# A change to a kernel

A Trainium2 kernel in raw Bass. Each change is traced through the code before it is run; then its result is given, and at the end why.

## The inputs

The reference program's inputs, by name, type and shape:

~~~text
x: float32 [2, 512, 144]
cond_1152: float32 [2, 144]
L0_cond_W_qkv: float32 [144, 432]
L0_cond_b_qkv: float32 [432]
L0_cond_W_proj: float32 [144, 144]
L0_cond_b_proj: float32 [144]
L0_cond_W_fc1: float32 [144, 576]
L0_cond_b_fc1: float32 [576]
L0_cond_W_fc2: float32 [576, 144]
L0_cond_b_fc2: float32 [144]
L0_cond_W_ada: float32 [144, 864]
L0_cond_b_ada: float32 [864]
L1_cond_g1: float32 [1]
L1_cond_g2: float32 [1]
L1_cond_qkv_w: float32 [432, 144]
L1_cond_qkv_b: float32 [432]
L1_cond_qg: float32 [1]
L1_cond_kg: float32 [1]
L1_cond_proj_w: float32 [144, 144]
L1_cond_proj_b: float32 [144]
L1_cond_fc1_w: float32 [576, 144]
L1_cond_fc1_b: float32 [576]
L1_cond_fc2_w: float32 [144, 576]
L1_cond_fc2_b: float32 [144]
L1_cond_ada_w: float32 [864, 144]
L1_cond_ada_b: float32 [864]
L2_cond_w_adaln: float32 [144, 864]
L2_cond_b_adaln: float32 [864]
L2_cond_w_qkv: float32 [144, 432]
L2_cond_b_qkv: float32 [432]
L2_cond_w_proj: float32 [144, 144]
L2_cond_b_proj: float32 [144]
L2_cond_w_gate: float32 [144, 4]
L2_cond_w1: float32 [4, 144, 576]
L2_cond_b1: float32 [4, 576]
L2_cond_w2: float32 [4, 576, 144]
L2_cond_b2: float32 [4, 144]
L3_cond_w_mod: float32 [144, 864]
L3_cond_b_mod: float32 [864]
L3_cond_w_qkv: float32 [144, 432]
L3_cond_b_qkv: float32 [432]
L3_cond_g_q: float32 [9]
L3_cond_g_k: float32 [9]
L3_cond_w_proj: float32 [144, 144]
L3_cond_b_proj: float32 [144]
L3_cond_w1: float32 [144, 576]
L3_cond_b1: float32 [576]
L3_cond_w2: float32 [576, 144]
L3_cond_b2: float32 [144]
~~~

## The kernel

This version passes the check below. Parts that the changes do not touch are left out, as marked.

~~~python
import math
from contextlib import ExitStack
import concourse.bass as bass
from concourse import mybir
ALU = mybir.AluOpType
ACT = mybir.ActivationFunctionType
AX = mybir.AxisListType
F32 = mybir.dt.float32
BF16 = mybir.dt.bfloat16
I32 = mybir.dt.int32
P = 128
B, L, C = 2, 512, 144
H, HD = 16, 9
TAIL = C - P
ONE = TAIL
FF = 4 * C
FC = -(-FF // P)
FR = FF - (FC - 1) * P
NT = L // P
NK = L // P
G = 4
NG = H // G
NE = 4
SPLIT = 3
BLOCK = 32
MROW = SPLIT * BLOCK
KW = (SPLIT - 1) * HD + BLOCK
OC = 32
STEPS = G * NK
LAYERS = 4
PHASES = LAYERS * B
JOBS = PHASES + 2
LN_EPS = 1e-6
TINY = 1e-24
GELU_CUBE = 0.044715
GELU_SCALE = (2 / math.pi) ** 0.5
FAR = 32.0
ROOT_GUESS = float(0x5F3759DF)
NORMED = (1, 3)
SHIFT1, SCALE1, SHIFT2, SCALE2 = range(4)
ADA = {SHIFT1: 0, SCALE1: 1, SHIFT2: 3, SCALE2: 4}
GATES = (2, 5)
def has_post(j):
    return j >= 2
def has_pre(j):
    return j < PHASES
def post_layer(j):
    return (j - 2) // 2
def pre_layer(j):
    return j // 2
def is_moe(j):
    return has_post(j) and post_layer(j) == 2
def normed(j):
    return has_pre(j) and pre_layer(j) in NORMED
def start_of(job, j, t):
    return j == job and isinstance(t, int) and t == 0
def experts(j):
    return (NE if is_moe(j) else 1) if has_post(j) else 0
class Steps:
    def __init__(self, sem, per):
        self.sem, self.per = sem, per
    def upto(self, j, t, k):
        return sum(NT * int(self.per(i)) for i in range(j)) + t * int(self.per(j)) + k
class Count:
    def __init__(self):
        self.base, self.n = 0, 0
    def loop(self, i, first, per):
        self.start, self.per = self.base + self.n, per
        self.base, self.n = self.start + (i - first) * per, 0
    def end_loop(self, count):
        assert self.n == self.per, f"counts in the loop's body: {self.n}"
        self.base, self.n = self.start + count * self.per, 0
    def value(self):
        return self.base + self.n
class Chain(Count):
    def __init__(self, eng, sem):
        super().__init__()
        self.eng, self.sem = eng, sem
    def __call__(self, ins):
        self.n += 1
        ins.then_inc(self.sem, 1)
        self.eng.wait_ge(self.sem, self.value())
def build(nc, a, out):
    with ExitStack() as ctx:
        def sb(name, shape, dt=F32):
            return ctx.enter_context(nc.sbuf_tensor(name, shape, dt))
        def sem(name):
            return ctx.enter_context(nc.semaphore(name))
        ps = ctx.enter_context(nc.psum_tensor("ps", [P, 8, 512], F32))
# ... lines 90 to 92 left out
        X = sb("X", [P, B * NT * C])
# ... lines 94 to 120 left out
        qk = sb("qk", [P, 2 * H, HD])
        sq = sb("sq", [P, 2 * H, HD])
        rest = sb("rest", [P, 2 * H, HD])
        q_parts = sb("q_parts", [P, H, BLOCK], BF16)
        k_parts = sb("k_parts", [P, H, KW], BF16)
        hsum = sb("hsum", [P, 2 * H])
        hvar = sb("hvar", [P, 2 * H])
# ... lines 128 to 159 left out
        W = [wset[0], wset[1], wset[2], wset[0]]
# ... lines 161 to 211 left out
        def unit(p, u):
            return p * NG + u
# ... lines 214 to 236 left out
        v_stored = Steps(sem("v_stored"), has_pre)
        qk_squared = Steps(sem("qk_squared"), lambda j: has_pre(j) and pre_layer(j) == 1)
        qk_ready = Steps(sem("qk_ready"), normed)
        high_ready = Steps(sem("high_ready"), has_pre)
        parts_ready = Steps(sem("parts_ready"), has_pre)
# ... lines 242 to 267 left out
        def rows_of(rows, j, t, g):
            n = (j % B) * H + g * G
            return rows[0:MROW].rearrange("p (n l) -> p n l", l=L)[:, n:n + G, bass.ds(t * P, P)]
        hidden = ps[:].rearrange("p n f -> p (n f)")[:, D0 * 512 + 3 * P:(D1 + 1) * 512]
        flat_bend = bend[:].rearrange("p c q -> p (c q)")
        def group_of(m, p, u):
            n = (p % B) * NT
            return m[:].rearrange("p (t h d) -> p t h d", t=B * NT, d=HD)[:, n:n + NT, bass.ds(u * G, G), :]
        @block.sync
        def _(sp):
            n_small = [0]
            def rows(dst, src, s):
                sp.dma_start(dst, src).then_inc(s, 16)
            sp.dma_start(X[:].rearrange("p (t c) -> p t c", c=C),
                         a["x"].rearrange("b (t p) c -> p (b t) c", p=P)).then_inc(x_in, 16)
# ... lines 283 to 298 left out
            def flat(name):
                return a[name].rearrange("(o n) -> o n", o=1)
            def load(l, qkv, bqkv, proj, bproj, w1=None, b1=None, w2=None, b2=None):
                w, s = W[l], w_in[l]
                rows(w["qkv"][:], a[qkv][0:P], s)
# ... lines 304 to 356 left out
        SCALED = (1, 2, 3, 4)
        W_LOADS = [16 * 12, 16 * 4, 16 * (6 + 2 + 3 + NE + 2), 16 * 12]
        RAW_LOADS = 16 * 10
        ADA_LOADS = 16 * (2 * 3 + LAYERS)
        def misc_uses(j, A, M, N, D, R):
            return A + (G - 1) * M + N + D * experts(j) + 2 * NG * R
        def attended(p):
            n = 1
            for i in range(-1, p + 1):
                R = has_pre(i + 1)
                n += sum(misc_uses(i + 1, i >= 0, i >= 0 and s < NG - 1, i >= 0 and s > 0, True, R and s > 0)
                         for s in range(NG))
                if i < p:
                    n += misc_uses(i + 1, False, R, i >= 0, False, R)
            return n
        def slots(eng, slot, count=None, per=None):
            def loop(p, last, parts):
                with eng.Fori(1, last + 1) as s:
                    if count:
                        count.loop(s, 1, per(p + 1, *parts))
                    slot(p, p + 1, s, *parts)
                if count:
                    count.end_loop(last)
            slot(-1, 0, 0, False, False, False, True, False)
            loop(-1, NG - 1, (False, False, False, True, True))
            slot(-1, 0, NG, False, True, False, False, True)
            for p in range(PHASES):
                R = has_pre(p + 1)
                slot(p, p + 1, 0, True, True, False, True, False)
                loop(p, NG - 2, (True, True, True, True, R))
                slot(p, p + 1, NG - 1, True, False, True, True, R)
                slot(p, p + 1, NG, False, R, True, False, R)
            slot(PHASES, JOBS - 1, 0, False, False, False, True, False)
            loop(PHASES, NG - 1, (False, False, False, True, False))
        X2, O, QKV, CENTRE, PROJ, HIGH, SUM, SPLIT_QK, XN1, X1 = 0, 1, 2, 3, 3, 4, 4, 5, 6, 7
        FC1, INNER, OUTER, FC2 = 8, 1, 2, 3
        ROWS = (6, 7, 8, 9, 10, 11, 12, 13)
        VALUES, TURN = 1, 3
        TURNOVER_ROWS = (6, 7, 9, 11, 13, 15, 17, 19)
        TURNOVER_MAX = 8
        def fc1_at(e):
            return FC1 + e * FC2
        def added_at(j):
            return fc1_at(experts(j)) if has_post(j) else 1
        def length(j, s, M, D, R):
            n = STEPS + (TURNOVER_MAX if is_turnover(s) else 0)
            if not M and is_turnover(s):
                n = TURN + 1
            return max(n, added_at(j) + 2 if D else 0)
        def is_turnover(s):
            return isinstance(s, int) and s == NG
        def of_maxima(p, s):
            return (p + 1, 0, TURNOVER_MAX) if is_turnover(s) else (p, s + 1, 0)
        def rows_at(n, s):
            table = TURNOVER_ROWS if is_turnover(s) else ROWS
            return table.index(n) if n in table else None
        @block.tensor
        def _(pe):
            pe.wait_ge(ident_made, 1)
            pe.wait_ge(raw_in, RAW_LOADS)
            for n, (src, dst) in enumerate(turns):
                if n >= 8:
                    pe.wait_ge(turn_sbuf, n - 7)
                k, m = src.shape[0], src.shape[1]
                pe.transpose(ps[0:m, n % 8, 0:k], src, ident[0:k, 0:k]).then_inc(turn_psum, 1)
            pe.wait_ge(turn_sbuf, len(turns))
            pe.wait_ge(ada_in, ADA_LOADS)
# ... lines 424 to 446 left out
            def use_misc():
                pe.wait_ge(misc_free, misc.value() + 1)
                misc.n += 1
            def score_keys(p, u, n, rows_stored):
                kt, h = divmod(n, G)
                if kt == 0 and h == G - 1:
                    pe.wait_ge(misc_free, rows_stored + 2)
                pe.wait_ge(exp_done, unit(p, u) * STEPS + n + 1)
                head = ((p % B) * H + u * G + h) * L
                pe.matmul(ps[:, KEYB + n % 2], k_rows[:, bass.ds(head + kt * P, P)],
                          q_rows[:, bass.ds(head, L)], start=True, stop=True).then_inc(key_scores, 1)
            def score_queries(p, u, n):
                h, qt = divmod(n, NT)
                pe.wait_ge(max_taken, unit(p, u) * STEPS + n + 1)
                head = ((p % B) * H + u * G + h) * L
                pe.matmul(ps[:, MAXB + n % 2], q_rows[0:MROW, bass.ds(head + qt * P, P)],
                          k_rows[0:MROW, bass.ds(head, L)], start=True, stop=True).then_inc(max_scores, 1)
            def turn_max(p, s, h):
                pe.wait_ge(max_split, unit(p, s) * G + h + 1)
                use_misc()
                for qt in range(NT):
                    last = pe.matmul(ps[MROW:MROW + 2, MISC, qt * P:(qt + 1) * P], mx_parts[:, h, qt, :],
                                     identb[:], start=True, stop=True)
                last.then_inc(max_rows, 1)
            def values(p, u, kt):
                pe.wait_ge(exp_done, unit(p, u) * STEPS + (kt + 1) * G + 2)
                if kt == 0:
                    pe.wait_ge(v_staged, unit(p, u) + 1)
                    pe.wait_ge(attn_t_ready, unit(p, u) + 1)
                for h in range(G):
                    last = pe.matmul(ps[OC * h:OC * (h + 1), OUTB], v_unit[:, kt, h, :], probs[:, kt, h, :],
                                     start=(kt == 0), stop=(kt == NK - 1))
                if kt == NK - 1:
                    last.then_inc(pv_done, 1)
            def turn_attn(p, u):
                pe.wait_ge(attn_t_ready, unit(p, u) + 2)
                use_misc()
                for qt in range(NT):
                    last = pe.transpose(ps[:, MISC, qt * P:(qt + 1) * P], attn_t[:, qt * P:(qt + 1) * P], ident[:])
                last.then_inc(attn_psum, 1)
            def turn_x(j, t, k):
                pe.wait_ge(x_normed.sem, x_normed.upto(j, t, k))
                pe.transpose(ps[:, D0, 0:P], xn[:, 0:P], ident[:])
                pe.transpose(ps[0:TAIL, D0, P:2 * P], xn[:, P:C], ident[:]).then_inc(xT_psum.sem, 1)
            def post(n, j, t):
                l = post_layer(j)
                if n == O:
                    pe.wait_ge(hT_ready.sem, hT_ready.upto(j, t, 0))
                    if not start_of(2, j, t):
                        pe.wait_ge(hid_ready.sem, hid_ready.upto(j, t, 0))
                    pe.wait_ge(o_staged.sem, o_staged.upto(j, t, 1))
                    pe.transpose(ps[:, D0, 0:P], o_tile[:, 0:P], ident[:])
                    pe.transpose(ps[0:TAIL, D0, P:2 * P], o_tile[:, P:C], ident[:]).then_inc(oT_psum.sem, 1)
                if n == PROJ:
                    if isinstance(t, int) and t == 0 and j % 2 == 0:
                        pe.wait_ge(w_in[l], W_LOADS[l])
                        pe.wait_ge(weights_scaled, SCALED[l])
                    pe.wait_ge(oT_ready.sem, oT_ready.upto(j, t, 1))
                    w = W[l]
                    pe.matmul(ps[:, D0, 0:C], oT[:], w["proj"][:], start=True, stop=False)
                    pe.matmul(ps[:, D0, 0:C], oT_tail[:], w["proj_tail"][:],
                              start=False, stop=True).then_inc(proj_psum.sem, 1)
                if n == X1:
                    turn_x(j, t, 1)
                if n == FC1:
                    pe.wait_ge(hT_ready.sem, hT_ready.upto(j, t, 1))
                    pe.wait_ge(parts_ready.sem, parts_ready.upto(j, t, 0))
                    if is_moe(j):
                        pe.matmul(ps[:, D0, 0:NE], hT[:], w_gate[:], start=True, stop=False)
                        pe.matmul(ps[:, D0, 0:NE], hT_tail[:], w_gate_tail[:],
                                  start=False, stop=True).then_inc(logits_psum.sem, 1)
                        pe.wait_ge(logits_read.sem, logits_read.upto(j, t, 1))
                for e in range(experts(j) + 1):
                    if n == fc1_at(e):
                        if e:
                            pe.wait_ge(hid_ready.sem, hid_ready.upto(j, t, e))
                        if e < experts(j):
                            fc1(j, t, e)
                        if e:
                            fc2(j, t, e - 1)
            def pre(n, j, t):
                l = pre_layer(j)
                if n == X2:
                    turn_x(j, t, 1 + has_post(j))
                if n == QKV:
                    if isinstance(t, int) and t == 0 and j % 2 == 0:
                        pe.wait_ge(w_in[l], W_LOADS[l])
                        pe.wait_ge(weights_scaled, SCALED[l])
                    pe.wait_ge(hT_ready.sem, hT_ready.upto(j, t, 1 + has_post(j)))
                    if not has_post(j) and not start_of(0, j, t):
                        pe.wait_ge(parts_ready.sem, parts_ready.upto(j, t, 0))
                    w = W[l]
                    pe.matmul(ps[:, D1, 0:3 * C], hT[:], w["qkv"][:], start=True, stop=False)
                    pe.matmul(ps[:, D1, 0:3 * C], hT_tail[:], w["qkv_tail"][:],
                              start=False, stop=True).then_inc(qkv_psum.sem, 1)
            def turn_rows(j, t, i):
                if i == 0:
                    pe.wait_ge(parts_ready.sem, parts_ready.upto(j, t, 1))
                use_misc()
                g, parts, step = i // 2, k_parts if i % 2 else q_parts, HD if i % 2 else 0
                for h in range(G):
                    for r in range(SPLIT):
                        last = pe.matmul(ps[r * BLOCK:(r + 1) * BLOCK, MISC, h * P:(h + 1) * P],
                                         parts[:, g * G + h, r * step:r * step + BLOCK], identb[:],
                                         start=True, stop=True)
                last.then_inc(rows_psum.sem, 1)
# ... lines 553 to 561 left out
            def fc2(j, t, e):
                w = W[post_layer(j)]
                use_misc()
                for c in range(FC):
                    last = pe.matmul(ps[:, MISC, 0:C], hid[:, (c + 1) % FC, :], w["w2"][:, e, c, :],
                                     start=(c == 0), stop=(c == FC - 1))
                last.then_inc(mlp_psum.sem, 1)
            def slot(p, j, s, A, M, N, D, R):
                rows_stored = misc.value()
                mp, mg, m0 = of_maxima(p, s)
                for n in range(length(j, s, M, D, R)):
                    m = n - m0
                    if A and n < STEPS:
                        score_keys(p, s, n, rows_stored)
                    if M and 0 <= m < STEPS:
                        if is_turnover(s) and m == 0:
                            pe.wait_ge(misc_free, misc.value() + 1)
                        score_queries(mp, mg, m)
                    if A and n == 0:
                        turn_max(p, s, G - 1)
                    if A and n % G == 1 and G < n < STEPS:
                        values(p, s, n // G - 1)
                    if M and m % NT == 1 and NT < m < STEPS:
                        turn_max(mp, mg, m // NT - 1)
                    if N and n == VALUES:
                        values(p, s - 1, NK - 1)
                    if N and n == TURN:
                        turn_attn(p, s - 1)
                    if R and rows_at(n, s) is not None:
                        turn_rows(j, s - 1, rows_at(n, s))
                    if R:
                        pre(n, j, s - 1)
                    if D and has_post(j):
                        post(n, j, s)
            slots(pe, slot, misc, misc_uses)
        @block.scalar
        def _(act):
            act.wait_ge(c_in, 32)
            act.wait_ge(tail_set, 1)
            act.activation(sT[:], cT[:], ACT.Exp, scale=-1.0)
            act.activation(sT_tail[0:TAIL], cT_tail[0:TAIL], ACT.Exp, scale=-1.0).then_inc(silu_exp, 1)
            for n, (l, g, b) in enumerate(gate_list):
                act.wait_ge(gates_psum, n + 1)
                act.activation(gate[:, l, g, b], ps[:, 2 + n % 6, 0:C],
                               ACT.Tanh if l == 1 else ACT.Copy).then_inc(gates_ready, 1)
            act.wait_ge(mods_ready, 1)
            act.wait_ge(presets, 1)
            def exps(p, u, n):
                act.wait_ge(key_scores, unit(p, u) * STEPS + n + 1)
                act.activation(probs[:, n // G, n % G], ps[:, KEYB + n % 2], ACT.Exp).then_inc(exp_done, 1)
            def store_max(p, s, h):
                act.wait_ge(max_rows, unit(p, s) * G + h + 1)
                head = ((p % B) * H + s * G + h) * L
                act.activation(q_rows[MROW:MROW + 2, bass.ds(head, L)], ps[MROW:MROW + 2, MISC],
                               ACT.Copy).then_inc(misc_free, 1)
            def modulate(j, t, k, l, first):
                b = j % B
                act.wait_ge(xT_psum.sem, xT_psum.upto(j, t, k))
                act.activation(hT[:], ps[:, D0, 0:P], ACT.Identity,
                               bias=mod[:, l, first, b:b + 1], scale=mod[:, l, first + 1, b:b + 1])
                act.activation(hT_tail[0:TAIL], ps[0:TAIL, D0, P:2 * P], ACT.Identity,
                               bias=mod_tail[0:TAIL, l, first, b:b + 1],
                               scale=mod_tail[0:TAIL, l, first + 1, b:b + 1]).then_inc(hT_ready.sem, 1)
            def square_hidden(j, t, e):
                act.wait_ge(hid_psum.sem, hid_psum.upto(j, t, e + 1))
                act.activation(flat_bend, hidden, ACT.Square, scale=GELU_CUBE ** 0.5).then_inc(hid_squared.sem, 1)
            def tanh_hidden(j, t, e):
                act.wait_ge(hid_inner.sem, hid_inner.upto(j, t, e + 1))
                act.activation(flat_bend, flat_bend, ACT.Tanh, scale=GELU_SCALE).then_inc(hid_tanh.sem, 1)
            def post(n, j, t):
                if n == O:
                    act.wait_ge(oT_psum.sem, oT_psum.upto(j, t, 1))
                    act.activation(oT[:], ps[:, D0, 0:P], ACT.Copy)
                    act.activation(oT_tail[0:TAIL], ps[0:TAIL, D0, P:2 * P], ACT.Copy).then_inc(oT_ready.sem, 1)
                if n == X1:
                    modulate(j, t, 1, post_layer(j), SHIFT2)
                if n == FC1 and is_moe(j):
                    act.wait_ge(top_ready.sem, top_ready.upto(j, t, 1))
                    act.activation(gex[:], lg[:], ACT.Exp, bias=neg_top[:]).then_inc(gate_exp.sem, 1)
                for e in range(experts(j)):
                    if n == fc1_at(e):
                        square_hidden(j, t, e)
                    if n == fc1_at(e) + INNER:
                        tanh_hidden(j, t, e)
            def pre(n, j, t):
                l = pre_layer(j)
                if n == X2:
                    modulate(j, t, 1 + has_post(j), l, SHIFT1)
                if n == QKV:
                    act.wait_ge(qkv_psum.sem, qkv_psum.upto(j, t, 1))
                    act.activation(v_all[:, bass.ds(((j % B) * NT + t) * C, C)], ps[:, D1, 2 * C:3 * C],
                                   ACT.Copy).then_inc(v_stored.sem, 1)
                    if l == 1:
                        act.activation(sq[:], ps[:, D1, 0:2 * C].rearrange("p (h d) -> p h d", d=HD),
                                       ACT.Square).then_inc(qk_squared.sem, 1)
                if n == (HIGH if normed(j) else QKV):
                    src = ps[:, D1, 0:2 * C].rearrange("p (h d) -> p h d", d=HD)
                    if normed(j):
                        act.wait_ge(qk_ready.sem, qk_ready.upto(j, t, 1))
                        src = qk[:]
                    act.activation(q_parts[:, :, 0:HD], src[:, 0:H], ACT.Copy)
                    act.activation(k_parts[:, :, 0:HD], src[:, H:2 * H], ACT.Copy).then_inc(high_ready.sem, 1)
            def store_q(j, t, g):
                act.wait_ge(rows_psum.sem, rows_psum.upto(j, t, 2 * g + 1))
                act.activation(rows_of(q_rows, j, t, g), ps[0:MROW, MISC].rearrange("p (h q) -> p h q", h=G),
                               ACT.Copy).then_inc(misc_free, 1)
            def slot(p, j, s, A, M, N, D, R):
                mp, mg, m0 = of_maxima(p, s)
                for n in range(length(j, s, M, D, R)):
                    m = n - m0
                    if A and n < STEPS:
                        exps(p, s, n)
                    if A and n == 0:
                        store_max(p, s, G - 1)
                    if M and m % NT == 1 and NT < m < STEPS:
                        store_max(mp, mg, m // NT - 1)
                    if N and n == VALUES:
                        act.wait_ge(pv_done, unit(p, s - 1) + 2)
                        act.activation(attn_t[:], ps[:, OUTB], ACT.Copy).then_inc(attn_t_ready, 1)
                    if R and rows_at(n, s) in (0, 2, 4, 6):
                        store_q(j, s - 1, rows_at(n, s) // 2)
                    if R:
                        pre(n, j, s - 1)
                    if D and has_post(j):
                        post(n, j, s)
            slots(act, slot)
        @block.vector
        def _(dve):
            link = Chain(dve, vchain)
            def scale_weights(l):
                w = W[l]
                if l not in NORMED:
                    for m in (w["qkv"][:, 0:C], w["qkv_tail"][0:ONE + 1, 0:C]):
                        dve.tensor_scalar(m, m, HD ** -0.5, None, ALU.mult)
                m = w["w2"][:, :, 0:FC - 1]
                dve.tensor_scalar(m, m, 0.5, None, ALU.mult)
                m = w["w2"][0:FR, :, FC - 1]
                dve.tensor_scalar(m, m, 0.5, None, ALU.mult)
                m = w["w2"][FR:FR + 1, :, FC - 1]
                dve.tensor_scalar(m, m, 0.5 / FAR, None, ALU.mult).then_inc(weights_scaled, 1)
            for w in wset:
                for name in ("qkv_tail", "proj_tail", "w1_tail"):
                    if name in w and (w is not wset[2] or name != "w1_tail"):
                        dve.memset(w[name][:], 0.0)
            for w in W[0], W[1], W[2]:
                dve.memset(w["w2"][FR:P, :, FC - 1], 0.0)
            dve.memset(w_gate_tail[:], 0.0).then_inc(rows_cleared, 1)
            dve.memset(q_parts[:], 0.0)
            dve.memset(k_parts[:], 0.0)
            dve.memset(oT_tail[:], 1.0)
            dve.memset(hT_tail[:], 1.0)
# ... lines 713 to 716 left out
            dve.memset(hid[:], 0.0).then_inc(presets, 1)
            dve.memset(rest[:], 0.0).then_inc(misc_free, 1)
            dve.memset(mx[:], 0.0).then_inc(exp_done, 1)
            dve.memset(st[:], 0.0).then_inc(exp_done, 1)
# ... lines 721 to 759 left out
            def maxima(p, s, n):
                h, qt = divmod(n, NT)
                dve.wait_ge(max_scores, unit(p, s) * STEPS + n + 1)
                dve.tensor_reduce(mx[:, h, qt:qt + 1], ps[:, MAXB + n % 2], AX.X, ALU.max).then_inc(max_taken, 1)
            def split_max(p, s, h):
                dve.wait_ge(max_taken, unit(p, s) * STEPS + (h + 1) * NT + 2)
                link(dve.tensor_copy(mx_parts[:, h, :, 0], mx[:, h]))
                dve.tensor_tensor(mx_parts[:, h, :, 1], mx[:, h], mx_parts[:, h, :, 0],
                                  ALU.subtract).then_inc(max_split, 1)
            def normalize(p, u):
                dve.wait_ge(attn_psum, unit(p, u) + 1)
                o = ps[:, MISC].rearrange("p (t h r) -> p t h r", t=NT, h=G)
                link(dve.reciprocal(rsum[:], o[:, :, :, HD]))
                dve.tensor_tensor(group_of(attn, p, u), o[:, :, :, 0:HD], rsum[:].unsqueeze(3).broadcast_to([P, NT, G, HD]),
                                  ALU.mult).then_inc(misc_free, 1)
            def norm_sum(l, x):
                if l == 1:
                    link(dve.tensor_tensor_reduce(tmp[:], x[:], x[:], 1.0, 0.0, ALU.mult, ALU.add, st[:, 0:1]))
                    dve.tensor_scalar(var[:], st[:, 0:1], TINY, None, ALU.max).then_inc(var_ready.sem, 1)
                else:
                    link(dve.bn_stats(st[:], x[:]))
                    dve.memset(pause[:], 0.0)
                    link(dve.bn_aggr(mv[:], st[:]))
                    dve.tensor_scalar(var[:], mv[:, 1:2], LN_EPS, None, ALU.add).then_inc(var_ready.sem, 1)
            def norm(j, t, k, l, x):
                if not (start_of(0, j, t) and k == 1):
                    dve.wait_ge(xT_psum.sem, xT_psum.upto(j, t, k - 1))
                dve.wait_ge(rstd_ready.sem, rstd_ready.upto(j, t, k))
                if l == 1:
                    dve.tensor_scalar(xn[:], x[:], rstd[:], None, ALU.mult).then_inc(x_normed.sem, 1)
                else:
                    dve.tensor_scalar(xn[:], x[:], mv[:, 0:1], rstd[:], ALU.subtract,
                                      ALU.mult).then_inc(x_normed.sem, 1)
            def route(j, t):
                dve.wait_ge(logits_psum.sem, logits_psum.upto(j, t, 1))
                dve.tensor_copy(lg[:], ps[:, D0, 0:NE]).then_inc(logits_read.sem, 1)
                dve.wait_ge(logits_read.sem, logits_read.upto(j, t, 1))
                dve.tensor_reduce(neg_top[:], lg[:], AX.X, ALU.max, negate=True).then_inc(top_ready.sem, 1)
                own = lg[:].unsqueeze(2).broadcast_to([P, NE, NE])
                other = lg[:].unsqueeze(1).broadcast_to([P, NE, NE])
                dve.tensor_tensor(above[:], other, own, ALU.is_gt)
                link(dve.tensor_tensor(ties[:], other, own, ALU.is_equal))
                link(dve.tensor_tensor(ties[:], ties[:], earlier[:], ALU.mult))
                link(dve.tensor_tensor(above[:], above[:], ties[:], ALU.add))
                link(dve.tensor_reduce(rank[:], above[:], AX.X, ALU.add))
                link(dve.tensor_scalar(rank[:], rank[:], 1.5, None, ALU.is_lt))
                dve.wait_ge(gate_exp.sem, gate_exp.upto(j, t, 1))
                link(dve.tensor_tensor(cw[:], gex[:], rank[:], ALU.mult))
                link(dve.tensor_reduce(gsum[:], cw[:], AX.X, ALU.add))
                link(dve.reciprocal(gsum[:], gsum[:]))
                link(dve.tensor_scalar(cw[:], cw[:], gsum[:], None, ALU.mult))
            def take_mlp(j, t, e):
                l, b = post_layer(j), j % B
                dve.wait_ge(mlp_psum.sem, mlp_psum.upto(j, t, e + 1))
                out = ps[:, MISC, 0:C]
                if not is_moe(j):
                    dve.tensor_tensor(tmp[:], out, gate[:, l, 1, b], ALU.mult).then_inc(mlp_read.sem, 1)
                elif e == 0:
                    dve.tensor_scalar(acc[:], out, cw[:, 0:1], None, ALU.mult).then_inc(mlp_read.sem, 1)
                else:
                    dve.scalar_tensor_tensor(out=acc[:], in0=out, scalar=cw[:, e:e + 1], in1=acc[:],
                                             op0=ALU.mult, op1=ALU.add).then_inc(mlp_read.sem, 1)
                dve.wait_ge(mlp_read.sem, mlp_read.upto(j, t, e + 1))
                dve.memset(pause[:], 0.0).then_inc(misc_free, 1)
                if e + 1 < experts(j):
                    return
                if is_moe(j):
                    link(dve.tensor_tensor(tmp[:], acc[:], gate[:, l, 1, b], ALU.mult))
                dve.tensor_tensor(X[:, bass.ds((b * NT + t) * C, C)], xa[:], tmp[:],
                                  ALU.add).then_inc(x_stored.sem, 1)
                link(dve.tensor_tensor(xm[:], xa[:], tmp[:], ALU.add))
            def root_heads():
                link(dve.tensor_scalar(newton[:].bitcast(I32), hvar[:].bitcast(I32), 1, None,
                                       ALU.logical_shift_right))
                dve.tensor_scalar(hvar[:], hvar[:], -0.5, None, ALU.mult)
                link(dve.tensor_scalar(hrstd[:].bitcast(I32), newton[:].bitcast(I32), -1.0, ROOT_GUESS,
                                       ALU.mult, ALU.add))
                for _ in range(3):
                    link(dve.tensor_tensor(newton[:], hrstd[:], hrstd[:], ALU.mult))
                    link(dve.tensor_tensor(newton[:], newton[:], hvar[:], ALU.mult))
                    link(dve.scalar_tensor_tensor(out=hrstd[:], in0=newton[:], scalar=1.5, in1=hrstd[:],
                                                  op0=ALU.add, op1=ALU.mult))
            def hidden_inner(j, t, e):
                dve.wait_ge(hid_squared.sem, hid_squared.upto(j, t, e + 1))
                dve.scalar_tensor_tensor(out=flat_bend, in0=flat_bend, scalar=1.0, in1=hidden, op0=ALU.add,
                                         op1=ALU.mult).then_inc(hid_inner.sem, 1)
            def hidden_outer(j, t, e):
                dve.wait_ge(hid_tanh.sem, hid_tanh.upto(j, t, e + 1))
                if e:
                    dve.wait_ge(mlp_psum.sem, mlp_psum.upto(j, t, e))
                dve.scalar_tensor_tensor(out=hid[:].rearrange("p c q -> p (c q)"), in0=flat_bend, scalar=1.0,
                                         in1=hidden, op0=ALU.add, op1=ALU.mult).then_inc(hid_ready.sem, 1)
            def normalize_heads(j, t):
                src = ps[:, D1, 0:2 * C].rearrange("p (h d) -> p h d", d=HD)
                heads = lambda m: m.unsqueeze(2).broadcast_to([P, 2 * H, HD])
                if pre_layer(j) == 3:
                    dve.wait_ge(v_stored.sem, v_stored.upto(j, t, 1))
                    link(dve.tensor_reduce(hsum[:], src, AX.X, ALU.add))
                    link(dve.tensor_scalar(hsum[:], hsum[:], 1.0 / HD, None, ALU.mult))
                    link(dve.tensor_tensor(qk[:], src, heads(hsum[:]), ALU.subtract))
                    link(dve.tensor_tensor(sq[:], qk[:], qk[:], ALU.mult))
                    link(dve.tensor_reduce(hvar[:], sq[:], AX.X, ALU.add))
                    link(dve.tensor_scalar(hvar[:], hvar[:], 1.0 / HD, LN_EPS, ALU.mult, ALU.add))
                    root_heads()
                    link(dve.tensor_tensor(qk[:], qk[:], heads(hrstd[:]), ALU.mult))
                    two = qk[:].rearrange("p (s h) d -> p s h d", s=2)
                    dve.tensor_tensor(two, two, head_gain[:].unsqueeze(2).broadcast_to([P, 2, H, HD]),
                                      ALU.mult).then_inc(qk_ready.sem, 1)
                else:
                    dve.wait_ge(qk_squared.sem, qk_squared.upto(j, t, 1))
                    link(dve.tensor_reduce(hvar[:], sq[:], AX.X, ALU.add))
                    link(dve.tensor_scalar(hvar[:], hvar[:], TINY, None, ALU.max))
                    root_heads()
                    for i in range(2):
                        part = hrstd[:, i * H:(i + 1) * H]
                        link(dve.tensor_scalar(part, part, one_gain[:, 2 + i:3 + i], None, ALU.mult))
                    dve.tensor_tensor(qk[:], src, heads(hrstd[:]), ALU.mult).then_inc(qk_ready.sem, 1)
            def split_qk(j, t):
                src = qk[:] if normed(j) else ps[:, D1, 0:2 * C].rearrange("p (h d) -> p h d", d=HD)
                dve.wait_ge(high_ready.sem, high_ready.upto(j, t, 1))
                part = lambda m, i: m[:, :, i * HD:(i + 1) * HD]
                dve.tensor_tensor(rest[:, 0:H], src[:, 0:H], part(q_parts, 0), ALU.subtract)
                link(dve.tensor_tensor(rest[:, H:2 * H], src[:, H:2 * H], part(k_parts, 0), ALU.subtract))
                dve.tensor_copy(part(k_parts, 3), part(k_parts, 0))
                dve.tensor_copy(part(q_parts, 1), rest[:, 0:H])
                link(dve.tensor_copy(part(k_parts, 1), rest[:, H:2 * H]))
                dve.tensor_copy(part(k_parts, 4), part(k_parts, 1))
                dve.tensor_tensor(part(q_parts, 2), rest[:, 0:H], part(q_parts, 1), ALU.subtract)
                dve.tensor_tensor(part(k_parts, 2), rest[:, H:2 * H], part(k_parts, 1),
                                  ALU.subtract).then_inc(parts_ready.sem, 1)
            def residual(n, j, t):
                l, b = post_layer(j), j % B
                here = X[:, bass.ds((b * NT + t) * C, C)]
                if has_post(j):
                    if n == SUM:
                        dve.wait_ge(proj_psum.sem, proj_psum.upto(j, t, 1))
                        link(dve.tensor_tensor(tmp[:], ps[:, D0, 0:C], gate[:, l, 0, b], ALU.mult))
                        link(dve.tensor_tensor(xa[:], here, tmp[:], ALU.add))
                        norm_sum(l, xa)
                    if n == XN1:
                        norm(j, t, 1, l, xa)
                    if n == FC1 and is_moe(j):
                        route(j, t)
                    for e in range(experts(j)):
                        if n == fc1_at(e) + INNER:
                            hidden_inner(j, t, e)
                        if n == fc1_at(e) + OUTER:
                            hidden_outer(j, t, e)
                        if n == fc1_at(e + 1):
                            take_mlp(j, t, e)
                elif n == added_at(j):
                    if not start_of(0, j, t):
                        dve.wait_ge(x_normed.sem, x_normed.upto(j, t, 0))
                    link(dve.tensor_scalar(xm[:], here, 1.0, None, ALU.mult))
                if n == added_at(j) and has_pre(j):
                    norm_sum(pre_layer(j), xm)
                if n == added_at(j) + 1 and has_pre(j):
                    norm(j, t, 1 + has_post(j), pre_layer(j), xm)
            def pre(n, j, t):
                if n == CENTRE and normed(j):
                    normalize_heads(j, t)
                if n == (SPLIT_QK if normed(j) else CENTRE):
                    split_qk(j, t)
            def store_k(j, t, g):
                dve.wait_ge(rows_psum.sem, rows_psum.upto(j, t, 2 * g + 2))
                dve.tensor_scalar(rows_of(k_rows, j, t, g), ps[0:MROW, MISC].rearrange("p (h q) -> p h q", h=G),
                                  1.0, None, ALU.mult).then_inc(misc_free, 1)
            def links(j, A, M, N, D, R):
                norm_links = lambda l: 1 if l == 1 else 2
                n = G * M + N
                if D and has_post(j):
                    n += 3 + norm_links(post_layer(j)) + (10 if is_moe(j) else 0)
                if D and has_pre(j):
                    n += norm_links(pre_layer(j)) + (not has_post(j))
                if R:
                    n += 2 + {1: 4 + 11, 3: 7 + 11}.get(pre_layer(j), 0)
                return n
            def slot(p, j, s, A, M, N, D, R):
                if isinstance(s, int) and s == 0 and j in (3, 5):
                    dve.wait_ge(w_in[2 if j == 3 else 3], W_LOADS[2 if j == 3 else 3])
                    scale_weights(2 if j == 3 else 3)
                mp, mg, m0 = of_maxima(p, s)
                for n in range(length(j, s, M, D, R)):
                    m = n - m0
                    if M and 0 <= m < STEPS:
                        maxima(mp, mg, m)
                        if m % NT == NT - 1:
                            split_max(mp, mg, m // NT)
                    if N and n == TURN:
                        normalize(p, s - 1)
                    if R and rows_at(n, s) in (1, 3, 5, 7):
                        store_k(j, s - 1, rows_at(n, s) // 2)
                    if R:
                        pre(n, j, s - 1)
                    if D:
                        residual(n, j, s)
            slots(dve, slot, link, links)
        @block.gpsimd
        def _(pool):
            link = Chain(pool, pchain)
            for m in (ident, identb):
                link(pool.memset(m[:], 0.0))
                link(pool.affine_select(out=m[:], in_=m[:], compare_op=ALU.not_equal, fill=1.0, base=0,
                                        pattern=[[-1, P]], channel_multiplier=1))
            pool.memset(v_unit[:], 0.0).then_inc(ident_made, 1)
            pool.wait_ge(ident_made, 1)
            link(pool.memset(v_unit[:, :, :, HD:HD + 1], 1.0))
            link(pool.memset(earlier[:], 0.0))
            for e in range(1, NE):
                link(pool.memset(earlier[:, e, 0:e], 1.0))
            pool.wait_ge(mods_psum, 1)
            pool.wait_ge(gates_psum, len(gate_list))
            pool.memset(W[2]["w1_tail"], 0.0).then_inc(rows_cleared, 1)
            pool.wait_ge(rows_cleared, 2)
            pool.wait_ge(turn_sbuf, len(turns))
            pool.memset(k_rows[MROW:P], -1.0).then_inc(pool_presets, 1)
            pool.wait_ge(pool_presets, 1)
            pool.wait_ge(half_ready, 1)
            def root(steps, ready, j, t, k, dst, src):
                pool.wait_ge(ready.sem, ready.upto(j, t, k))
                pool.tensor_tensor(dst, src, half[:], ALU.pow).then_inc(steps.sem, 1)
                pool.wait_ge(steps.sem, steps.upto(j, t, k))
            def stage_v(p, u):
                pool.wait_ge(pv_done, unit(p, u) + 1)
                pool.tensor_copy(v_unit[:, :, :, 0:HD], group_of(v_all, p, u)).then_inc(v_staged, 1)
                pool.wait_ge(v_staged, unit(p, u) + 1)
            def slot(p, j, s, A, M, N, D, R):
                if D and has_post(j):
                    pool.wait_ge(misc_free, attended(j - 2) + 1)
                    if not start_of(2, j, s):
                        pool.wait_ge(oT_psum.sem, oT_psum.upto(j, s, 0))
                    pool.tensor_copy(o_tile[:], attn[:, bass.ds(((j % B) * NT + s) * C, C)]).then_inc(o_staged.sem, 1)
                    pool.wait_ge(o_staged.sem, o_staged.upto(j, s, 1))
                if A:
                    pool.wait_ge(v_stored.sem, v_stored.upto(p, NT, 0))
                    stage_v(p, s)
                if D and has_post(j):
                    root(rstd_ready, var_ready, j, s, 1, rstd[:], var[:])
                if D and has_pre(j):
                    root(rstd_ready, var_ready, j, s, 1 + has_post(j), rstd[:], var[:])
            slots(pool, slot)
_OUTS = [((2, 512, 144), "float32")]
def kernel(**inputs):
# ... lines 1003 to 1008 left out
    for name, value in inputs.items():
        v = _np.ascontiguousarray(value)
        arrays[f"in_{name}_dram"] = v
        args[name] = nc.dram_tensor(f"in_{name}_dram", v.shape, _mybir.dt.from_np(v.dtype), kind="ExternalInput").ap()
    shape, dtype = _OUTS[0]
    out = nc.dram_tensor("out_0_dram", shape, _mybir.dt.from_np(_np.dtype(dtype)), kind="ExternalOutput").ap()
# ... lines 1015 to 1018 left out
~~~

## The check

Each version is built for the chip and then run in the instruction-level simulator with its race detector on. The run must end, and the outputs must be finite and agree with the reference within bounds. A version can fail by a data race, a semaphore race, a deadlock, NaN or inf, wrong values, a read of memory that it has not written, or a refusal by the build. The simulator fills memory that was never written with NaN and refuses most reads of bytes that still belong to an earlier tile.

## Change 1, to the kernel above

~~~diff
--- before.py
+++ after.py
@@ -388,16 +388,27 @@
                 slot(p, p + 1, NG, False, R, True, False, R)
             slot(PHASES, JOBS - 1, 0, False, False, False, True, False)
             loop(PHASES, NG - 1, (False, False, False, True, False))
-        X2, O, QKV, CENTRE, PROJ, HIGH, SUM, SPLIT_QK, XN1, X1 = 0, 1, 2, 3, 3, 4, 4, 5, 6, 7
+        X2, QKV = 0, 2
+        VARIANCE, ROOT, HEADS, NORMED_SPLIT = 3, 4, 5, 6
+        SPLIT, SPLIT_REST = 3, 1
+        O, PROJ, SUM, XN1, X1 = 1, 3, 4, 6, 7
         FC1, INNER, OUTER, FC2 = 8, 1, 2, 3
+        MOE_FC1, MOE_INNER, MOE_OUTER, MOE_FC2 = 8, 1, 2, 3
         ROWS = (6, 7, 8, 9, 10, 11, 12, 13)
+        NORMED_ROWS = (8, 9, 10, 11, 12, 13, 14, 15)
         VALUES, TURN = 1, 3
         TURNOVER_ROWS = (6, 7, 9, 11, 13, 15, 17, 19)
         TURNOVER_MAX = 8
-        def fc1_at(e):
-            return FC1 + e * FC2
+        def fc1_at(j, e):
+            return MOE_FC1 + e * MOE_FC2 if is_moe(j) else FC1 + e * FC2
+        def inner_at(j, e):
+            return fc1_at(j, e) + (MOE_INNER if is_moe(j) else INNER)
+        def outer_at(j, e):
+            return fc1_at(j, e) + (MOE_OUTER if is_moe(j) else OUTER)
         def added_at(j):
-            return fc1_at(experts(j)) if has_post(j) else 1
+            return fc1_at(j, experts(j)) if has_post(j) else 1
+        def split_at(j):
+            return NORMED_SPLIT if normed(j) else SPLIT
         def length(j, s, M, D, R):
             n = STEPS + (TURNOVER_MAX if is_turnover(s) else 0)
             if not M and is_turnover(s):
@@ -407,8 +418,8 @@
             return isinstance(s, int) and s == NG
         def of_maxima(p, s):
             return (p + 1, 0, TURNOVER_MAX) if is_turnover(s) else (p, s + 1, 0)
-        def rows_at(n, s):
-            table = TURNOVER_ROWS if is_turnover(s) else ROWS
+        def rows_at(n, j, s):
+            table = TURNOVER_ROWS if is_turnover(s) else NORMED_ROWS if normed(j) else ROWS
             return table.index(n) if n in table else None
         @block.tensor
         def _(pe):
@@ -508,7 +519,7 @@
                               start=False, stop=True).then_inc(proj_psum.sem, 1)
                 if n == X1:
                     turn_x(j, t, 1)
-                if n == FC1:
+                if n == fc1_at(j, 0):
                     pe.wait_ge(hT_ready.sem, hT_ready.upto(j, t, 1))
                     pe.wait_ge(parts_ready.sem, parts_ready.upto(j, t, 0))
                     if is_moe(j):
@@ -517,7 +528,7 @@
                                   start=False, stop=True).then_inc(logits_psum.sem, 1)
                         pe.wait_ge(logits_read.sem, logits_read.upto(j, t, 1))
                 for e in range(experts(j) + 1):
-                    if n == fc1_at(e):
+                    if n == fc1_at(j, e):
                         if e:
                             pe.wait_ge(hid_ready.sem, hid_ready.upto(j, t, e))
                         if e < experts(j):
@@ -587,8 +598,8 @@
                         values(p, s - 1, NK - 1)
                     if N and n == TURN:
                         turn_attn(p, s - 1)
-                    if R and rows_at(n, s) is not None:
-                        turn_rows(j, s - 1, rows_at(n, s))
+                    if R and rows_at(n, j, s) is not None:
+                        turn_rows(j, s - 1, rows_at(n, j, s))
                     if R:
                         pre(n, j, s - 1)
                     if D and has_post(j):
@@ -635,13 +646,13 @@
                     act.activation(oT_tail[0:TAIL], ps[0:TAIL, D0, P:2 * P], ACT.Copy).then_inc(oT_ready.sem, 1)
                 if n == X1:
                     modulate(j, t, 1, post_layer(j), SHIFT2)
-                if n == FC1 and is_moe(j):
+                if n == fc1_at(j, 0) and is_moe(j):
                     act.wait_ge(top_ready.sem, top_ready.upto(j, t, 1))
                     act.activation(gex[:], lg[:], ACT.Exp, bias=neg_top[:]).then_inc(gate_exp.sem, 1)
                 for e in range(experts(j)):
-                    if n == fc1_at(e):
+                    if n == fc1_at(j, e):
                         square_hidden(j, t, e)
-                    if n == fc1_at(e) + INNER:
+                    if n == inner_at(j, e):
                         tanh_hidden(j, t, e)
             def pre(n, j, t):
                 l = pre_layer(j)
@@ -654,7 +665,7 @@
                     if l == 1:
                         act.activation(sq[:], ps[:, D1, 0:2 * C].rearrange("p (h d) -> p h d", d=HD),
                                        ACT.Square).then_inc(qk_squared.sem, 1)
-                if n == (HIGH if normed(j) else QKV):
+                if n == (split_at(j) if normed(j) else QKV):
                     src = ps[:, D1, 0:2 * C].rearrange("p (h d) -> p h d", d=HD)
                     if normed(j):
                         act.wait_ge(qk_ready.sem, qk_ready.upto(j, t, 1))
@@ -678,8 +689,8 @@
                     if N and n == VALUES:
                         act.wait_ge(pv_done, unit(p, s - 1) + 2)
                         act.activation(attn_t[:], ps[:, OUTB], ACT.Copy).then_inc(attn_t_ready, 1)
-                    if R and rows_at(n, s) in (0, 2, 4, 6):
-                        store_q(j, s - 1, rows_at(n, s) // 2)
+                    if R and rows_at(n, j, s) in (0, 2, 4, 6):
+                        store_q(j, s - 1, rows_at(n, j, s) // 2)
                     if R:
                         pre(n, j, s - 1)
                     if D and has_post(j):
@@ -849,44 +860,51 @@
                     dve.wait_ge(mlp_psum.sem, mlp_psum.upto(j, t, e))
                 dve.scalar_tensor_tensor(out=hid[:].rearrange("p c q -> p (c q)"), in0=flat_bend, scalar=1.0,
                                          in1=hidden, op0=ALU.add, op1=ALU.mult).then_inc(hid_ready.sem, 1)
-            def normalize_heads(j, t):
+            def normalize_heads(n, j, t):
                 src = ps[:, D1, 0:2 * C].rearrange("p (h d) -> p h d", d=HD)
                 heads = lambda m: m.unsqueeze(2).broadcast_to([P, 2 * H, HD])
-                if pre_layer(j) == 3:
-                    dve.wait_ge(v_stored.sem, v_stored.upto(j, t, 1))
-                    link(dve.tensor_reduce(hsum[:], src, AX.X, ALU.add))
-                    link(dve.tensor_scalar(hsum[:], hsum[:], 1.0 / HD, None, ALU.mult))
-                    link(dve.tensor_tensor(qk[:], src, heads(hsum[:]), ALU.subtract))
-                    link(dve.tensor_tensor(sq[:], qk[:], qk[:], ALU.mult))
+                three = pre_layer(j) == 3
+                if n == VARIANCE:
+                    if three:
+                        dve.wait_ge(v_stored.sem, v_stored.upto(j, t, 1))
+                        link(dve.tensor_reduce(hsum[:], src, AX.X, ALU.add))
+                        link(dve.tensor_scalar(hsum[:], hsum[:], 1.0 / HD, None, ALU.mult))
+                        link(dve.tensor_tensor(qk[:], src, heads(hsum[:]), ALU.subtract))
+                        link(dve.tensor_tensor(sq[:], qk[:], qk[:], ALU.mult))
+                    else:
+                        dve.wait_ge(qk_squared.sem, qk_squared.upto(j, t, 1))
                     link(dve.tensor_reduce(hvar[:], sq[:], AX.X, ALU.add))
-                    link(dve.tensor_scalar(hvar[:], hvar[:], 1.0 / HD, LN_EPS, ALU.mult, ALU.add))
+                    if three:
+                        link(dve.tensor_scalar(hvar[:], hvar[:], 1.0 / HD, LN_EPS, ALU.mult, ALU.add))
+                    else:
+                        link(dve.tensor_scalar(hvar[:], hvar[:], TINY, None, ALU.max))
+                if n == ROOT:
                     root_heads()
+                if n == HEADS and three:
                     link(dve.tensor_tensor(qk[:], qk[:], heads(hrstd[:]), ALU.mult))
                     two = qk[:].rearrange("p (s h) d -> p s h d", s=2)
                     dve.tensor_tensor(two, two, head_gain[:].unsqueeze(2).broadcast_to([P, 2, H, HD]),
                                       ALU.mult).then_inc(qk_ready.sem, 1)
-                else:
-                    dve.wait_ge(qk_squared.sem, qk_squared.upto(j, t, 1))
-                    link(dve.tensor_reduce(hvar[:], sq[:], AX.X, ALU.add))
-                    link(dve.tensor_scalar(hvar[:], hvar[:], TINY, None, ALU.max))
-                    root_heads()
+                if n == HEADS and not three:
                     for i in range(2):
                         part = hrstd[:, i * H:(i + 1) * H]
                         link(dve.tensor_scalar(part, part, one_gain[:, 2 + i:3 + i], None, ALU.mult))
                     dve.tensor_tensor(qk[:], src, heads(hrstd[:]), ALU.mult).then_inc(qk_ready.sem, 1)
-            def split_qk(j, t):
+            def split_qk(n, j, t):
                 src = qk[:] if normed(j) else ps[:, D1, 0:2 * C].rearrange("p (h d) -> p h d", d=HD)
-                dve.wait_ge(high_ready.sem, high_ready.upto(j, t, 1))
                 part = lambda m, i: m[:, :, i * HD:(i + 1) * HD]
-                dve.tensor_tensor(rest[:, 0:H], src[:, 0:H], part(q_parts, 0), ALU.subtract)
-                link(dve.tensor_tensor(rest[:, H:2 * H], src[:, H:2 * H], part(k_parts, 0), ALU.subtract))
-                dve.tensor_copy(part(k_parts, 3), part(k_parts, 0))
-                dve.tensor_copy(part(q_parts, 1), rest[:, 0:H])
-                link(dve.tensor_copy(part(k_parts, 1), rest[:, H:2 * H]))
-                dve.tensor_copy(part(k_parts, 4), part(k_parts, 1))
-                dve.tensor_tensor(part(q_parts, 2), rest[:, 0:H], part(q_parts, 1), ALU.subtract)
-                dve.tensor_tensor(part(k_parts, 2), rest[:, H:2 * H], part(k_parts, 1),
-                                  ALU.subtract).then_inc(parts_ready.sem, 1)
+                if n == split_at(j):
+                    dve.wait_ge(high_ready.sem, high_ready.upto(j, t, 1))
+                    dve.tensor_tensor(rest[:, 0:H], src[:, 0:H], part(q_parts, 0), ALU.subtract)
+                    link(dve.tensor_tensor(rest[:, H:2 * H], src[:, H:2 * H], part(k_parts, 0), ALU.subtract))
+                    dve.tensor_copy(part(k_parts, 3), part(k_parts, 0))
+                    dve.tensor_copy(part(q_parts, 1), rest[:, 0:H])
+                    link(dve.tensor_copy(part(k_parts, 1), rest[:, H:2 * H]))
+                if n == split_at(j) + SPLIT_REST:
+                    dve.tensor_copy(part(k_parts, 4), part(k_parts, 1))
+                    dve.tensor_tensor(part(q_parts, 2), rest[:, 0:H], part(q_parts, 1), ALU.subtract)
+                    dve.tensor_tensor(part(k_parts, 2), rest[:, H:2 * H], part(k_parts, 1),
+                                      ALU.subtract).then_inc(parts_ready.sem, 1)
             def residual(n, j, t):
                 l, b = post_layer(j), j % B
                 here = X[:, bass.ds((b * NT + t) * C, C)]
@@ -898,14 +916,14 @@
                         norm_sum(l, xa)
                     if n == XN1:
                         norm(j, t, 1, l, xa)
-                    if n == FC1 and is_moe(j):
+                    if n == fc1_at(j, 0) and is_moe(j):
                         route(j, t)
                     for e in range(experts(j)):
-                        if n == fc1_at(e) + INNER:
+                        if n == inner_at(j, e):
                             hidden_inner(j, t, e)
-                        if n == fc1_at(e) + OUTER:
+                        if n == outer_at(j, e):
                             hidden_outer(j, t, e)
-                        if n == fc1_at(e + 1):
+                        if n == fc1_at(j, e + 1):
                             take_mlp(j, t, e)
                 elif n == added_at(j):
                     if not start_of(0, j, t):
@@ -916,10 +934,9 @@
                 if n == added_at(j) + 1 and has_pre(j):
                     norm(j, t, 1 + has_post(j), pre_layer(j), xm)
             def pre(n, j, t):
-                if n == CENTRE and normed(j):
-                    normalize_heads(j, t)
-                if n == (SPLIT_QK if normed(j) else CENTRE):
-                    split_qk(j, t)
+                if normed(j):
+                    normalize_heads(n, j, t)
+                split_qk(n, j, t)
             def store_k(j, t, g):
                 dve.wait_ge(rows_psum.sem, rows_psum.upto(j, t, 2 * g + 2))
                 dve.tensor_scalar(rows_of(k_rows, j, t, g), ps[0:MROW, MISC].rearrange("p (h q) -> p h q", h=G),
@@ -947,8 +964,8 @@
                             split_max(mp, mg, m // NT)
                     if N and n == TURN:
                         normalize(p, s - 1)
-                    if R and rows_at(n, s) in (1, 3, 5, 7):
-                        store_k(j, s - 1, rows_at(n, s) // 2)
+                    if R and rows_at(n, j, s) in (1, 3, 5, 7):
+                        store_k(j, s - 1, rows_at(n, j, s) // 2)
                     if R:
                         pre(n, j, s - 1)
                     if D:
~~~

### Trace

Step 1. The diff in order.
- Constants: `CENTRE`, `HIGH` and `SPLIT_QK` go. `VARIANCE, ROOT, HEADS, NORMED_SPLIT = 3, 4, 5, 6`, `SPLIT, SPLIT_REST = 3, 1`, `MOE_*` and `NORMED_ROWS` (8 to 15) arrive. `TURNOVER_ROWS` stays.
- `fc1_at(j, e)`, `inner_at`, `outer_at`, `split_at` and `rows_at(n, j, s)` are new or have a new signature.
- Tensor block: call sites of `fc1_at` and `rows_at`. They touch banks D0, D1 and MISC.
- Scalar block: call sites, and the high parts copy moves from n=4 to n=6 for normed phases (`q_parts`, `k_parts`, `high_ready`).
- Vector block: `normalize_heads` is spread over n=3, 4, 5. `split_qk` is spread over two steps, with `parts_ready` incremented in the second. `residual`, `pre` and `store_k` get new call sites.

Step 2. Does the new local `SPLIT` break a reader? The printed reader inside `build` is `for r in range(SPLIT)` in `turn_rows`, which runs after the assignment and gets 3, the same as the module value. `MROW` and `KW` are computed at module level. Lines 90 to 92, 94 to 120, 128 to 159, 161 to 211, 214 to 236 and 242 to 267 are left out; a reader there cannot be judged. No printed line reads a removed name.

Step 3. Do the MLP steps move? `MOE_FC1 + e * MOE_FC2` is 8, 11, 14, 17, 20, and the plain form is 8, 11. Both equal the old values. `inner_at` and `outer_at` add 1 and 2 as before, so `length` and `added_at` are unchanged. This hunk alters nothing. `fc1` itself is left out.

Step 4. Does the chain count still match `links`?
- Layer 1: reduce and max at n=3, `root_heads` at n=4 (2 + 9 = 11), two gain scales at n=5. That is 4 + 11.
- Layer 3: four links, then reduce, then scale at n=3, 11 at n=4, one at n=5. That is 7 + 11.
- `split_qk`: two links, both in the first half.

The body totals match `2 + {1: 4 + 11, 3: 7 + 11}`, so the `end_loop` assertion holds.

Step 5. Is data between the halves ordered? `hvar`, `hrstd` and `part(k_parts, 1)` are each followed by a link before the next half begins, so `tensor_copy(part(k_parts, 4), part(k_parts, 1))` reads finished bytes. The `part(q_parts, 1)` copy sits in front of the linked `k_parts` copy on the strict FIFO Vector queue.

Step 6. Ordinary slots of a normed phase: j=2, p=1, s=1, tile 0.
- DVE n=3, 4, 5: variance, root, heads, then `qk_ready`.
- ACT n=6: waits `qk_ready`, copies the high parts, increments `high_ready`.
- DVE n=6: `split_qk` first half. DVE n=7: second half, `parts_ready` incremented.
- PE n=8: `turn_rows(2, 0, 0)` waits `parts_ready`, already supplied from n=7. DVE's first `store_k` is at n=9.

The post part at n=8 also waits `parts_ready.upto(j, t, 0)`, which the previous tile's split satisfies at n=7. The last row is at n=15, inside `STEPS = 16`. No cycle here; s=2 and s=3 behave the same.

Step 7. Does the MISC order agree between engines in those slots? PE at n=9 does `turn_max`, then row 1; ACT takes the maximum and DVE takes row 1. At n=11 PE does row 3, then `fc2`; DVE does `store_k`, then `take_mlp`. At n=13 PE does `turn_max`, then row 5. The orders agree. The next slot's `rows_stored + 2` wait at n=3 follows the row of n=15 and the maximum of n=0.

Step 8. Turnover of an unnormed phase, for example p=-1, j=0, s=NG: `split_at` is 3, so the split finishes at n=4, and rows begin at n=6. Row 1 is stored at n=7, after the split. This closes.

Step 9. Turnover of a normed phase. `rows_at` reads `table = TURNOVER_ROWS if is_turnover(s) else NORMED_ROWS if normed(j) else ROWS`, so the turnover test comes first. Can j be normed there? `slot(p, p + 1, NG, False, R, True, False, R)` with p=1 gives j=2, `pre_layer(2) = 1`, in `NORMED`, and R is true. Row 0 is therefore at n=6 and row 1 at n=7, while `split_at(2)` is 6 and the half that increments `parts_ready` is at n=7.

Step 10. That slot by hand, t = s - 1 = 3.
- PE n=6: `turn_rows(2, 3, 0)` executes `pe.wait_ge(parts_ready.sem, parts_ready.upto(j, t, 1))`. `upto(2, 3, 1)` is 4 + 4 + 3 + 1 = 12.
- `parts_ready` so far: four tiles each of j=0 and j=1, three of j=2. That is 11.
- ACT n=6: rows index 0 sends it into `store_q(2, 3, 0)`, before `pre`. It waits `rows_psum.upto(2, 3, 1)`, which PE raises only after its `parts_ready` wait. ACT is thus stuck before the high copy of n=6.
- DVE n=6: `split_qk` waits `high_ready.upto(2, 3, 1)`, which ACT would raise in `pre` at n=6, after `store_q`.

The ring is PE on DVE (`parts_ready`), DVE on ACT (`high_ready`), ACT on PE (`rows_psum`).

Step 11. Could anything else break the ring? `high_ready` is incremented in the printed code only by the `k_parts` copy in ACT's `pre`; `parts_ready` only by the last op of `split_qk`; `rows_psum` only by `turn_rows`. Each is behind a blocked wait in its own engine's program order. Even if ACT passed, DVE at n=7 calls `store_k(2, 3, 0)` before `pre(7)`, waiting for row 1 of a PE still waiting on the `parts_ready` of that `pre`: a second ring. The former steps avoided both: high copy at n=4, split complete at n=5, rows from n=6.

Step 12. Is something met earlier? Phases j=0 and j=1 keep their old order (split at 3 and 4, rows from 6). Slots s=1 to 3 of j=2 pass by step 6. For `q_parts` and `k_parts` reuse, PE's rows of n=15 precede its `key_scores` or `pv_done` work of the next slot, and the next high copy is six steps in. No race emerges from the moved lines.

Step 13. The finding is certain on every schedule: at the turnover slot into j=2, three engines wait on each other through `parts_ready`, `high_ready` and `rows_psum`. The unseen readers of step 2 are a much weaker concern. The forecast is a deadlock.

Verdict before the run: it deadlocks (chance of passing: 3 in 100).

### Result

The version deadlocked.

~~~text
DeadlockException: Deadlock detected!
simulate(): machine quiescent with 23 timeline(s) still parked — deadlock:
  core 0 I-10519: parked on SemWait { wait: SyncWait { sync_type: semaphore, id: 164, ant_name: Some("rows_psum"), wait_mode: sem_ge_imm, wait_value: Some(89), wait_reg: None }, receive_overhead_ns: 8 }
  core 0 I-119: parked on SemWait { wait: SyncWait { sync_type: semaphore, id: 155, ant_name: Some("mlp_psum"), wait_mode: sem_ge_imm, wait_value: Some(8), wait_reg: None }, receive_overhead_ns: 0 }
  core 0 I-13974: parked on SemWait { wait: SyncWait { sync_type: semaphore, id: 162, ant_name: Some("high_ready"), wait_mode: sem_ge_imm, wait_value: Some(12), wait_reg: None }, receive_overhead_ns: 7 }
[cut]
~~~

## Trying a fix

Steps 9 to 11 found it: `high_ready` 12 is DVE's wait, `rows_psum` 89 (8 x 11 + 1) ACT's. PE's `parts_ready` 12 is not among the printed lines before the cut; `mlp_psum` 8 is likely a bystander. Rows need the split finished, and group 0 stored before maxima start.

~~~diff
--- before.py
+++ after.py
@@ -398,6 +398,6 @@
         NORMED_ROWS = (8, 9, 10, 11, 12, 13, 14, 15)
         VALUES, TURN = 1, 3
-        TURNOVER_ROWS = (6, 7, 9, 11, 13, 15, 17, 19)
-        TURNOVER_MAX = 8
+        TURNOVER_ROWS = (8, 9, 11, 13, 15, 17, 19, 21)
+        TURNOVER_MAX = 10
         def fc1_at(j, e):
             return MOE_FC1 + e * MOE_FC2 if is_moe(j) else FC1 + e * FC2
~~~

At turnover the high copy is at n=6, the split ends at n=7, and rows begin at n=8. Rows 0 and 1 still precede the first `score_queries`, now at n=10. Rows and maxima move together by two, so their MISC order stays; the length grows to 26 and the link and misc totals are unchanged. The remaining risk is an unseen reader of `TURNOVER_MAX` or `SPLIT`, or a fault in the normed MoE slots, where rows and `fc2` newly meet at n=14. Chance of passing: 90 in 100.

The patched version passed the check.

The pass confirms that rows from n=8 and maxima from n=10 break the ring, and that the normed MoE slots hold in the simulator; the patched version was not run on a chip. The patch cures the fault and keeps the spread steps. It also shifts rows and maxima by two in unnormed turnovers, whose split already ends at n=4. `rows_at` and `of_maxima` could apply the shift by `normed` alone. Calling the `mlp_psum` wait a bystander rests on left-out lines.

## Why change 1 failed

The rule comes from the code: a wait whose increment lies behind another wait of the same ring never ends. Before the change, the high copy at n=4 and the split at n=5 both came ahead of the first turnover row at n=6.

A chip would hang too: the ring is made of real semaphore waits, and the Trainium skill's page "Debugging Trainium Hangs" lists unsatisfiable waits as a cause.

The trace in hindsight. The forecast of a deadlock was right, by the right cause; steps 9 and 10 decided it. Step 12 is false in a detail: "keep their old order (split at 3 and 4, rows from 6)". The old unnormed split lay wholly at `CENTRE`, n=3; only the changed version puts its second half at n=4. Rows still follow it, so the conclusion stands. Step 2 left readers in left-out lines open; since the patched version passed with the new names in place, no such reader broke it.

To carry over. When a producer step is moved later in a hand-made schedule, compare it with every consumer table, the special one for the turnover slot included. Then check, engine by engine, whether a wait in the same or an earlier step stands ahead of the producer and depends on what it produces.
